# A change to a kernel

A Trainium2 kernel in raw Bass. Each change is traced through the code before it is run; then its result is given, and at the end why.

## The inputs

From the reference program:

~~~python
kernel_name = 'mk_perceiver_d2_seqx_r8_9d4441'
~~~

The reference program's inputs, by name, type and shape:

~~~text
x: float32 [128, 32, 128]
ctx_1024: float32 [128, 257, 128]
L0_xattn_Wk: float32 [128, 128]
L0_xattn_Wv: float32 [128, 128]
L0_xattn_bv: float32 [128]
L0_xattn_Wq: float32 [128, 128]
L0_xattn_bq: float32 [128]
L0_xattn_Wo: float32 [128, 128]
L0_xattn_bo: float32 [128]
L0_attn_Wq: float32 [128, 128]
L0_attn_bq: float32 [128]
L0_attn_Wk: float32 [128, 128]
L0_attn_bk: float32 [128]
L0_attn_Wv: float32 [128, 128]
L0_attn_bv: float32 [128]
L0_attn_Wpos: float32 [128, 128]
L0_attn_Wf: float32 [128, 128]
L0_attn_bf: float32 [128]
L0_attn_u: float32 [16, 8]
L0_attn_v: float32 [16, 8]
L0_attn_gamma: float32 [128]
L0_attn_beta: float32 [128]
L0_ffn_Wg: float32 [128, 8]
L0_ffn_alpha: float32 [8]
L0_ffn_ln_w: float32 [8, 128]
L0_ffn_ln_b: float32 [8, 128]
L0_ffn_fc1_w: float32 [8, 128, 512]
L0_ffn_fc1_b: float32 [8, 512]
L0_ffn_fc2_w: float32 [8, 512, 128]
L0_ffn_fc2_b: float32 [8, 128]
L1_xattn_Wq: float32 [128, 128]
L1_xattn_Wk: float32 [128, 128]
L1_xattn_Wv: float32 [128, 128]
L1_xattn_Wo: float32 [128, 128]
L1_xattn_bo: float32 [128]
L1_attn_w_q: float32 [128, 128]
L1_attn_w_k: float32 [128, 32]
L1_attn_w_v: float32 [128, 32]
L1_attn_w_o: float32 [128, 128]
L1_attn_norm_w: float32 [128]
L1_ffn_router_w: float32 [8, 128]
L1_ffn_w1: float32 [8, 128, 512]
L1_ffn_w2: float32 [8, 512, 128]
~~~

## The kernel

This version passes the check below. Parts that the changes do not touch are left out, as marked.

~~~python
from contextlib import ExitStack
import numpy as np
import concourse.bass as bass
from concourse import mybir
from concourse.alu_op_type import AluOpType as ALU
F32 = mybir.dt.float32
I32 = mybir.dt.int32
U32 = mybir.dt.uint32
ACT = mybir.ActivationFunctionType
AX = mybir.AxisListType
DS = bass.ds
P = 128
D = 128
SEQS, LEN = 128, 32
CTX = 257
B4 = P // LEN
TILES = SEQS // B4
HALF = TILES // 2
H, HD = 16, 8
G, H4 = 4, 4
KC = 86
# ... lines 22 to 36 left out
C_TRI, C_ONES = 288, 416
# ... lines 38 to 87 left out
        self.half, self.par, self.unroll = step + (p - stage) // unroll, (p - stage) % unroll, unroll
        self.two = self.par % 2
        self.known = isinstance(step, int)
        self.live = not self.known or 0 <= self.half < halves
# ... lines 92 to 96 left out
    def nth(self, each=1):
        return (self.n + 1) * each
    def nth_of_pair(self, each=1):
        return (self.half + 1) * each
    def past(self, back=1):
        return not self.known or self.n >= back
# ... lines 103 to 106 left out
    def before(self, back=1, each=1):
        return (self.n + 1 - back) * each
# ... lines 109 to 125 left out
class Tail:
# ... lines 127 to 129 left out
        self.x_new = m.sem(name + "_x_new")
# ... lines 131 to 172 left out
    def keep(self, dve, t):
        m, nc = self.m, self.m.nc
        dve.wait_ge(self.x_new, t.nth())
# ... lines 176 to 180 left out
    def pool_group(self, pool, g, t0, t1, negative, ratio):
# ... lines 182 to 186 left out
        rows, mul, neg = self.forms[-1], ALU.mult, negative[:, tiles]
# ... lines 188 to 229 left out
def setup_pass(m):
# ... lines 231 to 236 left out
    tail = Tail(m, "setup", [sinks(m, "z")])
# ... lines 238 to 241 left out
    with nc.Block() as block:
# ... lines 243 to 252 left out
        def _(pe):
# ... lines 254 to 260 left out
            for n, (vec, wt, row) in enumerate(bias):
# ... lines 262 to 265 left out
                mm(dst, ones_row, m.rows[0:1, row * D:(row + 1) * D], start=not vec, stop=True).then_inc(folded, 1)
# ... lines 267 to 270 left out
        def _(dve):
# ... lines 272 to 283 left out
            nc.vector.tensor_tensor(
                m.ptab[:, :, 1:1 + LEN].rearrange("p (h g) j -> p h g j", g=G),
                m.ps[5][:, 0:LEN].unsqueeze(1).unsqueeze(1).broadcast_to([P, H4, G, LEN]),
                c[:, C_M16:C_M16 + H].rearrange("p (g h) -> p h g", g=G).unsqueeze(3).broadcast_to(
                    [P, H4, G, LEN]), ALU.mult).then_inc(evac, 1)
# ... lines 289 to 297 left out
def cross_one_head(m):
# ... lines 299 to 305 left out
    tail = Tail(m, "p1", [sinks(m, "ln")])
    ident = m.const[:, C_ID:C_ID + P]
    ps = m.ps
    s0 = float(D) ** -0.5
    with ExitStack() as own, nc.Block() as block:
        sb = lambda n, shape: own.enter_context(nc.sbuf_tensor("p1_" + n, shape, F32))
        z, o, zT, qT, oT = sb("z", [P, 2, D]), sb("o", [P, 2, D]), sb("zT", [P, 2, P]), sb("qT", [P, 2, P]), sb("oT", [P, 2, P])
        prob = sb("prob", [P, 2, CTX])
        pT = sb("pT", [KC, 2, 3, P])
        xb = sb("xb", [P, 2, D])
        z2, z2T = sb("z2", [P, 2, D]), sb("z2T", [P, 2, P])
        nmax, total, recip = sb("nmax", [P, 2]), sb("total", [P, 4]), sb("recip", [P, 2])
# ... lines 318 to 336 left out
        def _(pe):
            def work(n, at):
# ... lines 339 to 350 left out
                if t.live:
                    pe.wait_ge(s["probs"], t.nth())
                    if t.past():
                        pe.wait_ge(s["pT"], t.before())
# ... lines 355 to 358 left out
                if t.live:
                    pe.wait_ge(s["oT"], t.nth())
                    if t.past():
                        pe.wait_ge(tail.x_new, t.before())
                    nc.tensor.matmul(ps[7][:, 0:D], oT[:, t.par, :], m.N0[:, :], start=True, stop=True).then_inc(s["y_ps"], 1)
# ... lines 364 to 366 left out
                if t.live:
                    pe.wait_ge(s["zT"], t.nth())
                    nc.tensor.matmul(ps[2][:, 0:P], m.M0[:, :], zT[:, t.par, :], start=True, stop=True).then_inc(s["q_ps"], 1)
# ... lines 370 to 374 left out
                if t.live:
                    pe.wait_ge(s["o"], t.nth())
                    if t.past():
                        pe.wait_ge(s["oT"], t.before())
                    nc.tensor.transpose(ps[1][:, 0:P], o[:, t.par, :], ident).then_inc(s["oT_ps"], 1)
# ... lines 380 to 382 left out
                if t.live:
                    pe.wait_ge(s["z"], t.nth())
                    nc.tensor.transpose(ps[0][:, 0:P], z[:, t.par, :], ident).then_inc(s["zT_ps"], 1)
                if t2.live:
                    pe.wait_ge(s["z2"], t2.nth())
                    nc.tensor.transpose(ps[0][:, P:2 * P], z2[:, t2.par, :], ident).then_inc(s["z2T_ps"], 1)
                t = at(4)
                if t.live:
                    pe.wait_ge(s["pT"], t.nth())
# ... lines 392 to 400 left out
                    last.then_inc(s["o_ps"], 1)
            each_step(STEPS, work)
        @block.scalar
        def _(act):
            def work(n, at):
# ... lines 406 to 418 left out
                if t.live:
                    act.wait_ge(s["maxed"], t.nth())
                    if t.past(2):
                        act.wait_ge(s["pT_ps"], t.before(2))
                        act.wait_ge(s["recip"], t.before(2))
# ... lines 424 to 429 left out
                if t.live:
# ... lines 431 to 433 left out
                    nc.scalar.activation(zT[:, t.par, :], ps[0][:, 0:P], ACT.Copy).then_inc(s["zT"], 1)
# ... lines 435 to 441 left out
                if t.live:
                    act.wait_ge(s["oT_ps"], t.nth())
                    if t.past(2):
                        act.wait_ge(s["y_ps"], t.before(2))
                    nc.scalar.activation(oT[:, t.par, :], ps[1][:, 0:P], ACT.Copy).then_inc(s["oT"], 1)
                t = at(4)
                if t.live:
                    act.wait_ge(s["o_ps"], t.nth())
                    act.wait_ge(s["recip"], t.nth())
                    if t.past(2):
                        act.wait_ge(s["oT_ps"], t.before(2))
                    nc.scalar.activation(o[:, t.par, :], ps[6][:, 0:D], ACT.Copy,
                                         scale=recip[:, t.par:t.par + 1]).then_inc(s["o"], 1)
            each_step(STEPS, work)
        @block.vector
        def _(dve):
            def work(n, at):
# ... lines 459 to 471 left out
                if t.live:
                    dve.wait_ge(s["pT_ps"], t.nth())
                    if t.past(2):
                        dve.wait_ge(s["o_ps"], t.before(2))
                    nc.vector.tensor_copy(pT[:85, t.par, 2, :], ps[5][:85, 2 * P:3 * P])
                    nc.vector.tensor_copy(pT[:KC, t.par, 0:2, :], ps[5][:KC, 0:2 * P]).then_inc(s["pT"], 1)
                    if t.past(2):
                        dve.wait_ge(s["o"], t.before(2))
                    nc.vector.reciprocal(recip[:, t.par:t.par + 1], total[:, t.par:t.par + 1]).then_inc(s["recip"], 1)
                t = at(6)
                if t.live:
                    dve.wait_ge(s["y_ps"], t.nth())
                    dve.wait_ge(s["xb"], t.nth())
                    nc.vector.tensor_tensor(m.X[:, t.cols()], ps[7][:, 0:D], xb[:, t.par, :],
                                            ALU.add).then_inc(tail.x_new, 1)
                    tail.dve(dve, t)
                t = at(7)
                if t.live:
                    dve.wait_ge(tail.pool_step, t.nth(tail.steps))
# ... lines 491 to 495 left out
        def _(pool):
            def work(n, at):
                t = at(4)
                if t.live:
                    if t.past(2):
                        pool.wait_ge(tail.x_new, t.before(2))
# ... lines 502 to 506 left out
                if t.live and t.past(RING):
                    pool.wait_ge(s["o_ps"], t.before(RING))
# ... lines 509 to 512 left out
def relative_scores(m):
# ... lines 514 to 516 left out
    FOUR, GROUPS = 4, LEN // 4
    with ExitStack() as own, nc.Block() as block:
        rows = own.enter_context(nc.sbuf_tensor("p3_rows", [P, 3, H4, FOUR, G, LEN], F32))
# ... lines 520 to 525 left out
        def _(pe):
            for q in range(GROUPS):
# ... lines 528 to 530 left out
                for k in range(FOUR):
# ... lines 532 to 536 left out
                    for g in range(G if i < LEN - 1 else 0):
                        strip, out = slice(32 * g, 32 * g + 32), bank_of(q, g)
# ... lines 539 to 543 left out
        def _(dve):
            for q in range(GROUPS):
                dve.wait_ge(done, q + 1)
                if q >= 3:
                    dve.wait_ge(stored[q % 3], 16 * H4 * (q // 3))
# ... lines 549 to 551 left out
        def _(act):
            for q in range(GROUPS):
                act.wait_ge(done, q + 1)
                if q >= 3:
                    act.wait_ge(stored[q % 3], 16 * H4 * (q // 3))
                for g in (2, 3):
                    nc.scalar.activation(evacuated(q, g), bank_of(q, g), ACT.Copy).then_inc(moved_a, 1)
        @block.sync
        def _(sp):
            for q in range(GROUPS):
                sp.wait_ge(moved, 2 * (q + 1))
                sp.wait_ge(moved_a, 2 * (q + 1))
                for h in range(H4):
                    sp.dma_start(m.bd_dram[:, h, q * FOUR:(q + 1) * FOUR, :],
                                 rows[:, q % 3, h].rearrange("p i g j -> p i (g j)")).then_inc(stored[q % 3], 16)
            for n in range(3):
# ... lines 568 to 575 stand in the diff
        self.m, self.tail, self.scaled = m, tail, layer == 0
        self.turned_ps, self.logit_ps, self.rank_ps = turned_ps, logit_ps, rank_ps
        self.count_ps = turned_ps[:, 0:E]
        self.o_done, self.zT_done = o_ps, zT_ps
        self.s = {n: m.sem(name + "_" + n) for n in (
            "loaded", "zT_ps", "zT", "logit_ps", "logits", "rev", "top", "sum", "carry", "rank_ps", "ranked", "prod",
# ... lines 582 to 584 left out
        T = self.GROUP
        self.zT = part("zT", [P, 2, 2 * P])
# ... lines 587 to 593 left out
        self.both, self.pairs, self.sums = (part(n, [P, 2, 2 + T, E]) for n in ("both", "pairs", "sums"))
# ... lines 595 to 602 left out
        self.full, self.before = part("full", [P, E, TILES]), part("before", [P, E, E])
# ... lines 604 to 607 left out
    def group_at(self, n, lag, span=1):
        k = n - self.READY - lag
        g, j = k // self.GROUP, k % self.GROUP
        return (g, j) if 0 <= g < TILES // self.GROUP and j < span else (None, None)
# ... lines 612 to 631 left out
        pool.wait_ge(self.s["dest"], TOPK)
    def pool_tail(self, pool, n):
        g, j = self.group_at(n, 1)
        if g is not None:
# ... lines 636 to 642 stand in the diff
            pool.wait_ge(s["x"], t + 1)
            m.nc.gpsimd.indirect_dma_start(
                m.xs_dram[:, :], bass.IndirectOffsetOnAxis(ap=self.slot[:, TOPK * t + k:TOPK * t + k + 1], axis=0),
                self.x[:, t, k, :], None).then_inc(self.scattered, 16)
    def pool_end(self, pool):
        pool.wait_ge(self.scattered, 16 * TOPK * TILES)
    def pe_turned_read(self, pe, n):
        k = n - 1 - self.READY - 2
        pairs = min(max(k // self.GROUP * 2 + min(k % self.GROUP + 1, 2), 0), TILES // 2)
        if pairs:
            pe.wait_ge(self.s["zT"], pairs)
    def pe_turn(self, pe, n):
        m, s = self.m, self.s
        g, j = self.group_at(n, 2, 2)
        if g is not None:
            pair = 2 * g + j
            if pair >= 1:
                pe.wait_ge(s["zT"], pair)
# ... lines 661 to 666 left out
    def pe_logits(self, pe, n):
        m, s = self.m, self.s
        g, j = self.group_at(n, 3, 2)
        if g is not None:
# ... lines 671 to 673 left out
            pe.wait_ge(s["zT"], pair + 1)
# ... lines 675 to 684 left out
    def pe_rank(self, pe, n):
        m, s = self.m, self.s
        g, j = self.group_at(n, 8)
        if g is not None:
# ... lines 689 to 695 left out
            tri, ones = m.const[:, C_TRI:C_TRI + P], m.const[:, C_ONES:C_ONES + P]
# ... lines 697 to 703 left out
    def pe_count(self, pe):
        s, groups = self.s, TILES // self.GROUP
        pe.wait_ge(s["carry"], groups + 1)
        pe.wait_ge(s["zT"], TILES // 2)
        self.m.nc.tensor.matmul(self.count_ps, self.m.const[:, C_ONES:C_ONES + P], self.carry[:, groups, :],
                                start=True, stop=True).then_inc(s["count_ps"], 1)
    def act_tags(self, act):
        m = self.m
        for k in range(TOPK):
            where = m.const[:, C_DEST:C_DEST + TOPK * TILES].rearrange("p (t k) -> p t k", k=TOPK)[:, :, k]
            m.nc.scalar.activation(self.x[:, :, k, D], where, ACT.Copy).then_inc(self.s["dest"], 1)
    def act_turned(self, act, n, newest):
        s = self.s
        g, j = self.group_at(n, 2, 2)
        if g is not None:
# ... lines 719 to 724 left out
            self.m.nc.scalar.activation(self.zT[:, pair % 2, :], self.turned_ps, ACT.Copy).then_inc(s["zT"], 1)
    def act_rows(self, act, n):
        m, s = self.m, self.s
        g, j = self.group_at(n, 1, 2)
        if g is not None:
            factor = m.RN if self.scaled else m.RZ
            for t in range(g * self.GROUP + 2 * j, g * self.GROUP + 2 * j + 2):
                act.wait_ge(self.tail.pool_step, self.tail.group_steps * g + self.tail.group_rows)
                m.nc.scalar.activation(
                    self.x[:, t, :, 0:D], m.X[:, t * D:(t + 1) * D].unsqueeze(1).broadcast_to([P, TOPK, D]),
# ... lines 735 to 741 stand in the diff
            self.m.nc.scalar.activation(self.slot[:, g * w:(g + 1) * w], self.slotf[:, g % 2, :], ACT.Copy).then_inc(s["slot"], 1)
    def act_gates(self, act):
        s = self.s
        act.wait_ge(s["slotf"], TILES // self.GROUP)
        self.m.nc.scalar.activation(self.ex[:, :], self.gap[:, :], ACT.Exp).then_inc(s["exp"], 1)
    def dve_begin(self, dve):
        m, nc, s, T = self.m, self.m.nc, self.s, self.GROUP
# ... lines 749 to 754 left out
        nc.vector.memset(m.job_expert[:, :], 0).then_inc(s["rev"], 1)
        dve.wait_ge(s["rev"], 6)
        dve.wait_ge(s["pad"], 1)
# ... lines 758 to 764 stand in the diff
                dve.wait_ge(self.o_done, weighed.nth())
            if g:
                dve.wait_ge(s["top"], self.TOP * g)
            products = self.logit_ps.rearrange("p (t e) -> p t e", e=E)
            if self.scaled:
                dve.wait_ge(self.tail.pool_step, self.tail.group_steps * (g + 1))
                ratio = self.ratio[:, g * self.GROUP:(g + 1) * self.GROUP].unsqueeze(2).broadcast_to([P, self.GROUP, E])
                self.m.nc.vector.tensor_tensor(self.logits[:, :, :], products, ratio, ALU.mult).then_inc(s["logits"], 1)
            else:
                self.m.nc.vector.tensor_copy(self.logits[:, :, :], products).then_inc(s["logits"], 1)
    def dve_choose(self, dve, n):
        s = self.s
        g, part = self.group_at(n, 5, 3)
        if g is None:
            return
        nc, T, top, now = self.m.nc, self.GROUP, self.TOP * g, g % 2
        tt, red = nc.vector.tensor_tensor, nc.vector.tensor_reduce
        each = lambda ap: ap.unsqueeze(2).broadcast_to([P, T, E])
        rev = self.rev[:, :].unsqueeze(1).broadcast_to([P, T, E])
        l, r, eq, at = self.logits[:, :, :], self.rest[:, :, :], self.same[:, :, :], self.spot[:, :]
        one, two = self.most[:, :, 0], self.most[:, :, 1]
        first, second = self.hots[:, g * T:(g + 1) * T, 0, :], self.hots[:, g * T:(g + 1) * T, 1, :]
        both, pairs, sums = self.both[:, now], self.pairs[:, now], self.sums[:, now]
# ... lines 788 to 809 left out
        if part == 2:
# ... lines 811 to 820 left out
            tt(sums[:, 2:2 + T, :], pairs[:, 2:2 + T, :], pairs[:, 0:T, :], ALU.add).then_inc(s["sum"], 1)
            dve.wait_ge(s["sum"], 2 * g + 2)
            dve.wait_ge(s["carry"], g + 1)
# ... lines 824 to 830 stand in the diff
        base = m.const[:, C_BASE:C_BASE + E].unsqueeze(1).broadcast_to([P, T, E])
        dve.wait_ge(s["rank_ps"], g + 1)
        if weighed.live:
            dve.wait_ge(self.o_done, weighed.nth())
        nc.vector.tensor_tensor(self.rank[:, :, :], self.rank_ps.rearrange("p (t e) -> p t e", e=E), base,
                                ALU.add).then_inc(s["ranked"], 1)
        dve.wait_ge(s["ranked"], g + 1)
        nc.vector.tensor_tensor(self.prod[:, :], self.hots[:, g * T:(g + 1) * T],
                                self.rank[:, :, :].unsqueeze(2).broadcast_to([P, T, TOPK, E]), ALU.mult).then_inc(s["prod"], 1)
        dve.wait_ge(s["prod"], g + 1)
        if g >= 2:
            dve.wait_ge(s["slot"], g - 1)
        nc.vector.tensor_reduce(self.slotf[:, g % 2, :], self.prod[:, :].rearrange("p t k e -> p (t k) e"), AX.X,
                                ALU.add).then_inc(s["slotf"], 1)
    def dve_table(self, dve):
# ... lines 846 to 849 left out
        count_i, full, before, job = self.count_i, self.full, self.before, self.job
# ... lines 851 to 855 left out
        nc.vector.reciprocal(m.gates[:, :, 0], den[:, :]).then_inc(s["step"], 1)
# ... lines 857 to 903 left out
def load_expert(m, eng, layer, e, done):
    part = slice(e * F, (e + 1) * F)
    eng.dma_start(m.w1[:, part], m.a[f"w1_{layer}"][:, part]).then_inc(done, 16)
    eng.dma_start(m.w2[:, part], m.a[f"w2_{layer}"][:, part]).then_inc(done, 16)
def self_attention(m, name, relative):
    nc, ps, c = m.nc, m.ps, m.const
    s = {n: m.sem(name + "_" + n) for n in (
        "z", "zT_ps", "zT", "qk_ps", "v_ps", "q_sum", "q", "k", "v", "scores", "summed", "maxed",
        "shifted", "probs", "pT", "o_ps", "recip", "o", "oT_ps", "oT", "y_ps", "xb", "zres", "ones",
        "experts_in", "b1_ps", "scaled", "negative")}
    bd_in = [m.sem(name + "_bd_in_a"), m.sem(name + "_bd_in_b")]
    tail = Tail(m, name, [sinks(m, "z")] + ([sinks(m, "ln")] if relative else []))
    ident = c[:, C_ID:C_ID + P]
    col = lambda n: m.cols[:, m.colidx[n]:m.colidx[n] + 1]
    scale = float(D if relative else HD) ** -0.5
    STEPS = TILES + Routing.AFTER
    quad = m.quad[:, :].rearrange("p (g n) -> p g n", g=G)
    zT_ps, oT_ps = ps[4][:, 0:P], ps[4][:, P:2 * P]
    q_ps, k_ps, q2_ps = ps[5][:, 0:P], ps[5][:, P:2 * P], ps[5][:, 2 * P:3 * P]
    v_ps, o_ps = ps[6], ps[7]
    y_ps = quad[:, 0, P:2 * P]
    FOLDS = range(36, 36 + E)
    with ExitStack() as own, nc.Block() as block:
        sb = lambda n, shape: own.enter_context(nc.sbuf_tensor(name + "_" + n, shape, F32))
# ... lines 928 to 934 stand in the diff
        o, oT, xb, zres = (sb(n, [P, 2, P]) for n in ("o", "oT", "xb", "zres"))
        negative = sb("negative", [P, TILES])
        routing = Routing(m, name + "_r", 0 if relative else 1, sb, own, tail, ps[4][:, 2 * P:4 * P], ps[7][:, 144:176],
                          ps[7][:, 192:224], s["o_ps"], s["zT_ps"])
# ... lines 939 to 945 left out
        rope = c[:, C_ROPE:C_ROPE + LEN].unsqueeze(1).broadcast_to([P, B4, LEN])
        by_seq = lambda ap: ap.rearrange("p (b i) -> p b i", i=LEN)
        by_head = lambda ap: ap.rearrange("p (n j) -> p n j", j=LEN)
        by_group = lambda ap: ap.rearrange("p (b g j) -> p g b j", b=B4, g=G)
        @block.sync
        def _(sp):
# ... lines 952 to 967 left out
            routing.sp_weights(sp)
            if relative:
                each_step(TILES + 2, work)
                sp.wait_ge(s["experts_in"], 16 * (2 * E + 4))
            routing.sp_gaps(sp)
        @block.tensor
# ... lines 974 to 987 stand in the diff
                            last = mm(quad[:, g, keys], q_all[rows, t.par, b], kT[rows, t.par, keys],
                                      start=True, stop=True, tile_position=(32 * g, 0))
                    last.then_inc(s["scores"], 1)
                t = at(1)
                if t.live:
                    pe.wait_ge(s["zT"], t.nth())
                    if t.past():
                        pe.wait_ge(s["q"], t.before())
# ... lines 996 to 1008 stand in the diff
                        pe.wait_ge(s["v"], t.before(1, H4))
# ... lines 1010 to 1016 stand in the diff
                        pe.wait_ge(s["summed"], at(3).nth())
                    mm(y_ps, oT[:, t.par, :], wo, start=True, stop=True).then_inc(s["y_ps"], 1)
                t = at(0)
                if t.live and t.past():
                    pe.wait_ge(s["zT"], t.before())
                routing.pe_turn(pe, n)
                if t.live:
                    pe.wait_ge(s["z"], t.nth())
                    nc.tensor.transpose(zT_ps, z[:, t.par, :], ident).then_inc(s["zT_ps"], 1)
# ... lines 1026 to 1028 left out
                routing.pe_rank(pe, n)
                routing.pe_logits(pe, n)
                if relative and n in FOLDS:
                    e = FOLDS.index(n)
                    pe.wait_ge(s["experts_in"], 16 * (2 * E + 4))
                    pe.wait_ge(s["v"], H4 * TILES)
# ... lines 1035 to 1038 left out
                if t.live:
                    pe.wait_ge(s["pT"], t.nth())
                    pe.wait_ge(s["v"], t.nth(H4))
                    for b in range(B4):
# ... lines 1043 to 1049 stand in the diff
            routing.pe_count(pe)
        @block.scalar
# ... lines 1052 to 1057 stand in the diff
                    if t.past(2):
# ... lines 1059 to 1070 stand in the diff
                    if t.past(2):
                        act.wait_ge(s["v_ps"], t.before(2))
                    four = by_seq(zT_ps).unsqueeze(2).broadcast_to([P, B4, H4, LEN])
                    if relative:
                        nc.scalar.activation(zT4[:, t.par], four, ACT.Identity, scale=col("gamma"),
                                             bias=col("beta")).then_inc(s["zT"], 1)
                    else:
                        nc.scalar.activation(zT4[:, t.par], four, ACT.Copy,
                                             scale=col("norm_w")).then_inc(s["zT"], 1)
                routing.act_turned(act, n, at(0))
                t = at(3)
                if t.live:
                    act.wait_ge(s["shifted"], t.nth())
# ... lines 1084 to 1102 stand in the diff
                        act.wait_ge(s["xb"], t.before(2))
                    nc.scalar.activation(zres[:, t.par, :], m.X[:, t.cols()], ACT.Identity, scale=m.RZ[:, t.cols(1)],
                                         bias=negative[:, t.cols(1)]).then_inc(s["zres"], 1)
                if relative and n - 1 in FOLDS:
# ... lines 1107 to 1109 left out
                    nc.scalar.activation(w, w, ACT.Copy, scale=m.ln_w[:, e:e + 1])
            routing.act_tags(act)
            each_step(STEPS, work)
            routing.act_gates(act)
            routing.gaps(act, range(E // 2, E))
        @block.vector
# ... lines 1116 to 1122 stand in the diff
            if relative:
                queries = q2_ps
                factor = c[:, C_M4G:C_M4G + H4].unsqueeze(1).unsqueeze(3).broadcast_to(four_heads)
            else:
# ... lines 1127 to 1132 stand in the diff
                        dve.wait_ge(s["zT_ps"], t.before(2))
                    normed(m, z[:, t.par, :], t, m.RN).then_inc(s["z"], 1)
                t = at(3)
                if t.live:
# ... lines 1137 to 1142 left out
                    else:
                        more = c[:, C_CAUSAL:C_CAUSAL + LEN].unsqueeze(1).unsqueeze(1).broadcast_to([P, G, B4, LEN])
# ... lines 1145 to 1153 left out
                if t.live:
                    dve.wait_ge(s["probs"], t.nth())
                    if t.past(2):
                        dve.wait_ge(s["o_ps"], t.before(2))
                    nc.vector.transpose(pT[:, t.par, :], prob[:, t.par, :]).then_inc(s["pT"], 1)
                t = at(1)
                if t.live:
                    dve.wait_ge(s["q_sum" if relative else "qk_ps"], t.nth())
                    if t.past(2):
                        dve.wait_ge(s["scores"], t.before(2))
                    nc.vector.tensor_tensor(q_all[:, t.par], by_seq(queries).unsqueeze(2).broadcast_to(four_heads),
# ... lines 1165 to 1190 stand in the diff
                                            bias_ps.rearrange("p (e f) -> p e f", f=FC),
                                            m.b1[:, :].rearrange("p (e f) -> p e f", f=FC), ALU.add).then_inc(s["scaled"], 1)
            routing.dve_begin(dve)
            each_step(STEPS, work)
            routing.dve_table(dve)
        @block.gpsimd
        def _(pool):
            def work(n, at):
                routing.pool_tail(pool, n)
                routing.pool_scatter(pool, n, 0)
                t = at(3)
                if t.live:
                    pool.wait_ge(s["maxed"], t.nth())
# ... lines 1204 to 1210 stand in the diff
                    if relative:
                        more = m.bA[:, :]
                    else:
                        pool.wait_ge(s["zres"], t.nth())
                        more = zres[:, t.par, :]
                    nc.gpsimd.tensor_tensor(xb[:, t.par, :], m.X[:, t.cols()], more, ALU.add).then_inc(s["xb"], 1)
                routing.pool_scatter(pool, n, 1)
            if not relative:
                minus = c[:, C_NEG:C_NEG + 1].broadcast_to([P, TILES])
# ... lines 1220 to 1222 left out
            routing.pool_begin(pool)
            each_step(STEPS, work)
            routing.pool_end(pool)
# ... lines 1226 to 1229 left out
def cross_many_heads(m):
    nc, ps, c = m.nc, m.ps, m.const
    LAST = 2 * P
    s = {n: m.sem("p6_" + n) for n in (
        "z", "zT_ps", "zT", "q_ps", "q", "kv_ps", "kv", "k_end", "scores", "most_a", "most_b", "exp_b", "pT_ps",
        "pT_a", "pT_b", "recip", "ends", "spread", "o_ps", "ended", "whole", "shared", "oT", "y_ps", "xb", "weighted")}
# ... lines 1236 to 1238 left out
    tail = Tail(m, "p6", [sinks(m, "z"), sinks(m, "rms")])
    ident = c[:, C_ID:C_ID + P]
# ... lines 1241 to 1244 left out
    o_ps, end_ps, share_ps, misc_ps = (ps[7][:, n * P:(n + 1) * P] for n in range(4))
    with ExitStack() as own, nc.Block() as block:
        sb = lambda n, shape: own.enter_context(nc.sbuf_tensor("p6_" + n, shape, F32))
        ctxT = sb("ctxT", [P, 2, B4, CTX])
        z, zT, oT, xb = (sb(n, [P, 2, P]) for n in ("z", "zT", "oT", "xb"))
# ... lines 1250 to 1254 left out
        pT = sb("pT", [P, 2, G, 2 * P])
        nm, total = (sb(n, [P, 2, G]) for n in ("nm", "total"))
        both = sb("both", [P, 2, 2, G])
# ... lines 1258 to 1265 left out
        def past(t, b, back):
            return t.past_unit(b, back, B4)
# ... lines 1268 to 1272 left out
        def _(sp):
            def work(at):
                t = at(0)
                if t.live:
                    if t.past(2):
                        sp.wait_ge(joined.x_new, t.before(2))
# ... lines 1279 to 1290 left out
        def _(pe):
            mm = nc.tensor.matmul
            def scores(t, b):
# ... lines 1294 to 1298 left out
                for g in range(G):
                    rows = slice(32 * g, 32 * g + 32)
# ... lines 1301 to 1322 left out
            def bank_read(at, b):
# ... lines 1324 to 1326 left out
                if b == 1 and at(2).live:
                    pe.wait_ge(s["zT"], at(2).nth())
                if b == 2 and at(2).live:
                    pe.wait_ge(s["q"], at(2).nth())
                if b == 3 and at(4).live:
                    pe.wait_ge(tail.x_new, at(4).nth())
# ... lines 1333 to 1336 left out
            def weigh(t, b):
# ... lines 1338 to 1344 left out
                last.then_inc(s["o_ps"], 1)
            def steps(at):
                cur, nxt, prev = at(3), at(2), at(4)
                for b in range(B4):
# ... lines 1349 to 1360 left out
                    if b == 0 and nxt.live:
                        pe.wait_ge(s["z"], nxt.nth())
                        nc.tensor.transpose(misc_ps, z[:, nxt.par, :], ident).then_inc(s["zT_ps"], 1)
                    if b == 1 and nxt.live:
                        mm(misc_ps, m.w["WqT_x"][:, :], zT[:, nxt.par, :], start=True, stop=True).then_inc(s["q_ps"], 1)
                    if b == 2 and prev.live:
                        pe.wait_ge(s["oT"], seq(prev, B4 - 1))
                        mm(misc_ps, oT[:, prev.par, :], m.w["WoT_x"][:, :], start=True, stop=True).then_inc(s["y_ps"], 1)
# ... lines 1369 to 1372 left out
        def _(act):
            def steps(at):
                cur = at(3)
                for b in range(B4):
                    if cur.live:
# ... lines 1378 to 1380 left out
                        if past(cur, b, 2):
                            act.wait_ge(s["recip"], seq(cur, b, 2))
# ... lines 1383 to 1390 left out
                    if t.live:
                        act.wait_ge(s["kv_ps"], seq(t, u))
                        if past(t, u, 8):
                            act.wait_ge(s["o_ps"], seq(t, u, 8))
                        nc.scalar.activation(kv[:, t.par, u, :].rearrange("p (k n) -> p k n", k=2)[:, :, 0:LAST], kv_ps,
                                             ACT.Copy).then_inc(s["kv"], 1)
                    t, u = near(at, b, -1)
                    if t.live:
                        act.wait_ge(s["pT_ps"], seq(t, u))
                        if past(t, u, 2):
                            act.wait_ge(s["o_ps"], seq(t, u, 2))
                        nc.scalar.activation(pT[:, u % 2, 0:2], turned_ps[0], ACT.Copy).then_inc(s["pT_a"], 1)
            over_tiles(act, 4, steps)
        @block.vector
        def _(dve):
            heads = c[:, C_M4G:C_M4G + H4]
            def finish(t, b):
                dve.wait_ge(s["o_ps"], seq(t, b))
# ... lines 1409 to 1414 left out
                nc.vector.tensor_tensor(whole[:, :], o_ps, ended[:, :], ALU.add).then_inc(s["whole"], 1)
                dve.wait_ge(s["whole"], seq(t, b))
                if past(t, b, 1):
                    dve.wait_ge(s["oT"], seq(t, b, 1))
                nc.vector.tensor_tensor(shared[:, :], whole[:, :], share_ps, ALU.mult).then_inc(s["shared"], 1)
                dve.wait_ge(s["shared"], seq(t, b))
                if b == 0 and t.past(2):
                    dve.wait_ge(s["y_ps"], t.before(2))
                nc.vector.tensor_reduce(oT[:, t.par, b * LEN:(b + 1) * LEN],
                                        shared[:, :].rearrange("p (h i) -> p i h", h=H4), AX.X, ALU.add).then_inc(s["oT"], 1)
# ... lines 1425 to 1431 left out
            def steps(at):
                cur, nxt, prev = at(3), at(2), at(4)
                for b in range(B4):
# ... lines 1435 to 1442 left out
                    if b == 1 and nxt.live:
# ... lines 1444 to 1446 left out
                        nc.vector.tensor_scalar(zT[:, nxt.par, :], misc_ps, s0, None, ALU.mult).then_inc(s["zT"], 1)
# ... lines 1448 to 1456 left out
                    if b == 3 and prev.live:
                        dve.wait_ge(s["y_ps"], prev.nth())
                        dve.wait_ge(s["xb"], prev.nth())
                        nc.vector.tensor_tensor(m.X[:, prev.cols()], misc_ps, xb[:, prev.par, :],
                                                ALU.add).then_inc(tail.x_new, 1)
# ... lines 1462 to 1464 left out
                    if t.live:
# ... lines 1466 to 1469 left out
                        nc.vector.reciprocal(both[:, u % 2, 0, :], total[:, u % 2, :]).then_inc(s["recip"], 1)
                        dve.wait_ge(s["pT_ps"], seq(t, u))
                        if past(t, u, 2):
                            dve.wait_ge(s["o_ps"], seq(t, u, 2))
                        nc.vector.tensor_copy(pT[:, u % 2, 2:4], turned_ps[1]).then_inc(s["pT_b"], 1)
# ... lines 1475 to 1480 left out
        def _(pool):
            mine = c[:, C_M4P:C_M4P + H4].unsqueeze(1).unsqueeze(3).broadcast_to([P, 2 * G, H4, HD])
            def steps(at):
                cur, nxt, prev = at(3), at(2), at(4)
                for b in range(B4):
# ... lines 1486 to 1494 left out
                    if b == 0 and t.live:
# ... lines 1496 to 1503 left out
                        nc.gpsimd.tensor_tensor(x, x, y2[:, 1, :], ALU.add).then_inc(joined.x_new, 1)
                    if b == 1 and prev.live:
                        if prev.past(2):
                            pool.wait_ge(tail.x_new, prev.before(2))
                        nc.gpsimd.tensor_tensor(xb[:, prev.par, :], m.X[:, prev.cols()], m.bX[:, :], ALU.add).then_inc(s["xb"], 1)
                    if done.live:
                        pool.wait_ge(s["recip"], seq(done, u))
                        pool.wait_ge(s["ends"], seq(done, u))
                        if past(done, u, 2):
                            pool.wait_ge(s["o_ps"], seq(done, u, 2))
                        nc.gpsimd.tensor_tensor(spread[:, u % 2],
                                                both[:, u % 2].rearrange("p k g -> p (k g)").unsqueeze(2).unsqueeze(3).broadcast_to(
                                                    [P, 2 * G, H4, HD]), mine, ALU.mult).then_inc(s["spread"], 1)
# ... lines 1517 to 1534 left out
def experts(m, name, layer):
    nc, ps = m.nc, m.ps
    s = {n: m.sem(name + "_" + n) for n in ("xT_ps", "xT", "w", "h_ps", "h", "aT", "y_ps", "y", "dest", "go")}
# ... lines 1538 to 1543 left out
    ident = m.const[:, C_ID:C_ID + P]
    biased = layer == 0
    with ExitStack() as own, nc.Block() as block:
        sb = lambda n, shape: own.enter_context(nc.sbuf_tensor(name + "_" + n, shape, F32))
# ... lines 1548 to 1586 left out
        def _(pe):
            held = []
            def work(at):
# ... lines 1590 to 1593 left out
                if t.live:
# ... lines 1595 to 1600 left out
                    last.then_inc(s["y_ps"], 1)
                t = at(1)
                if t.live:
# ... lines 1604 to 1606 left out
                    nc.tensor.transpose(ps[t.two][:, 0:P], x[:, t.par, 0:D], ident).then_inc(s["xT_ps"], 1)
# ... lines 1608 to 1673 left out
def combine(m, name):
    nc = m.nc
    GROUP = 4
    added = m.sem(name + "_added")
    y_in = [m.sem(name + f"_y_in{n}") for n in range(TILES // GROUP)]
    x_new, stored = m.sem(name + "_x_new"), m.sem(name + "_stored")
# ... lines 1680 to 1715 left out
def build(nc, a, out, upto=99):
    m = Chip()
    m.nc = nc
    with ExitStack() as ctx:
# ... lines 1720 to 1728 left out
        sb = lambda name, shape, dt=F32: ctx.enter_context(nc.sbuf_tensor("sb_" + name, shape, dt))
        m.six = ctx.enter_context(nc.psum_tensor("six", [P, 6 * 512], F32))
# ... lines 1731 to 1750 left out
        m.cols, m.rows = sb("cols", [P, len(COLS)]), sb("rows", [1, 3 * D])
# ... lines 1752 to 1815 left out
~~~

## The check

Each version is built for the chip and then run in the instruction-level simulator with its race detector on. The run must end, and the outputs must be finite and agree with the reference within bounds. A version can fail by a data race, a semaphore race, a deadlock, NaN or inf, wrong values, a read of memory that it has not written, or a refusal by the build. The simulator fills memory that was never written with NaN and refuses most reads of bytes that still belong to an earlier tile. The race detector takes semaphore waits and drains, with what follows from them, as order. Queue order serves between TensorE's matmuls and transposes, except in the row-tile case below; on another engine it does not order a compute instruction's write after an earlier compute instruction's read, whatever the distance. It also counts as data races, when nothing orders them, two engines on one PSUM bank and 32-partition quadrant, reads included; two matmuls from different row tiles of one tiling mode into one bank and quadrant; and two Pool instructions in which different Q7 cores both read or both write the same 16 partitions, the cores being counted from each operand's start partition. A wait on an engine's compute instruction covers its earlier compute instructions. Most reads of SBUF or PSUM bytes last written under another tensor's name are refused, padding included.

## Change 1, to the kernel above

~~~diff
--- before.py
+++ after.py
@@ -568,8 +568,8 @@
                 sp.wait_ge(stored[n], 16 * H4 * len(range(n, GROUPS, 3)))
 class Routing:
     GROUP = 4
-    READY = 8
-    AFTER = 18
+    READY = 9
+    AFTER = 19
     TOP = 12
     def __init__(self, m, name, layer, sb, own, tail, turned_ps, logit_ps, rank_ps, o_ps, zT_ps):
         nc = m.nc
@@ -636,7 +636,7 @@
             self.tail.pool_group(pool, g, g * self.GROUP, (g + 1) * self.GROUP, self.negative, self.ratio)
     def pool_scatter(self, pool, n, k):
         m, s = self.m, self.s
-        g, j = self.group_at(n, 9, self.GROUP)
+        g, j = self.group_at(n, 10, self.GROUP)
         if g is not None:
             t = g * self.GROUP + j
             pool.wait_ge(s["slot"], g + 1)
@@ -735,7 +735,7 @@
                     ACT.Identity, scale=factor[:, t:t + 1], bias=self.negative[:, t:t + 1]).then_inc(s["x"], 1)
     def act_slots(self, act, n):
         s = self.s
-        g, j = self.group_at(n, 9)
+        g, j = self.group_at(n, 10)
         if g is not None:
             w = TOPK * self.GROUP
             act.wait_ge(s["slotf"], g + 1)
@@ -758,7 +758,7 @@
         nc.vector.tensor_copy(self.pad[:, :, D], m.const[:, C_PAD:C_PAD + PADS]).then_inc(s["pad"], 1)
     def dve_logits(self, dve, n, weighed):
         s = self.s
-        g, j = self.group_at(n, 4)
+        g, j = self.group_at(n, 5)
         if g is not None:
             dve.wait_ge(s["logit_ps"], 2 * (g + 1))
             if weighed.live:
@@ -824,7 +824,7 @@
             tt(self.carry[:, g + 1, :], self.carry[:, g, :], sums[:, 1 + T, :], ALU.add).then_inc(s["carry"], 1)
     def dve_place(self, dve, n, weighed):
         s = self.s
-        g, j = self.group_at(n, 8)
+        g, j = self.group_at(n, 9)
         if g is None:
             return
         m, nc, T = self.m, self.m.nc, self.GROUP
@@ -928,7 +928,7 @@
         z, kT = (sb(n, [P, 2, P]) for n in ("z", "kT"))
         q_all = sb("q_all", [P, 2, B4, H4, LEN])
         zT4 = sb("zT4", [P, 2, B4, H4, LEN])
-        v_all = sb("v_all", [P, 2, B4 * G, H4, HD + 1])
+        v_all = sb("v_all", [P, 3, B4 * G, H4, HD + 1])
         bd = sb("bd", [P, 2, H * LEN])
         score, prob, pT = (sb(n, [P, 2, H * LEN]) for n in ("score", "prob", "pT"))
         mx, recip = sb("mx", [P, 2, H]), sb("recip", [P, 2, H])
@@ -974,14 +974,21 @@
         def _(pe):
             mm = nc.tensor.matmul
             def work(n, at):
+                t = at(6)
+                if t.live:
+                    pe.wait_ge(s["o"], t.nth())
+                    if at(1).live:
+                        pe.wait_ge(s["zT"], at(1).nth())
+                    routing.pe_turned_read(pe, n)
+                    nc.tensor.transpose(oT_ps, o[:, t.par, :], ident).then_inc(s["oT_ps"], 1)
                 t = at(3)
                 if t.live:
                     pe.wait_ge(s["q"], t.nth())
                     pe.wait_ge(s["k"], t.nth())
                     if t.past():
                         pe.wait_ge(s["summed"], t.before())
-                    if t.past(3):
-                        pe.wait_ge(tail.x_new, t.before(3))
+                    if t.past(4):
+                        pe.wait_ge(tail.x_new, t.before(4))
                     for b in range(B4):
                         for g in range(G):
                             rows, keys = slice(32 * g, 32 * g + 32), slice(b * LEN, (b + 1) * LEN)
@@ -996,13 +1003,6 @@
                         pe.wait_ge(s["k"], t.before())
                     mm(q_ps, wq, zT4[:, t.par, :, 0, :], start=True, stop=True)
                     mm(k_ps, wk, zT4[:, t.par, :, 0, :], start=True, stop=True).then_inc(s["qk_ps"], 1)
-                t = at(5)
-                if t.live:
-                    pe.wait_ge(s["o"], t.nth())
-                    if at(1).live:
-                        pe.wait_ge(s["zT"], at(1).nth())
-                    routing.pe_turned_read(pe, n)
-                    nc.tensor.transpose(oT_ps, o[:, t.par, :], ident).then_inc(s["oT_ps"], 1)
                 t = at(2)
                 if t.live:
                     if t.past():
@@ -1010,7 +1010,7 @@
                     for b in range(B4):
                         last = mm(v_ps[:, b * D:(b + 1) * D], zT4[:, t.par, b], wv, start=True, stop=True)
                     last.then_inc(s["v_ps"], 1)
-                t = at(5)
+                t = at(6)
                 if t.live:
                     pe.wait_ge(s["oT"], t.nth())
                     if at(3).live:
@@ -1043,7 +1043,7 @@
                         for g in range(G):
                             w, n = H4 * (HD + 1), b * G + g
                             last = mm(o_ps[b * LEN:(b + 1) * LEN, g * w:(g + 1) * w],
-                                      pT[:, t.par, n * LEN:(n + 1) * LEN], v_all[:, t.par, n],
+                                      pT[:, t.par, n * LEN:(n + 1) * LEN], v_all[:, t.n % 3, n],
                                       start=True, stop=True, tile_position=(0, b * LEN))
                     last.then_inc(s["o_ps"], 1)
             each_step(STEPS, work)
@@ -1052,6 +1052,12 @@
         def _(act):
             def work(n, at):
                 routing.act_slots(act, n)
+                t = at(6)
+                if t.live:
+                    act.wait_ge(s["oT_ps"], t.nth())
+                    if t.past(2):
+                        act.wait_ge(s["y_ps"], t.before(2))
+                    nc.scalar.activation(oT[:, t.par, :], oT_ps, ACT.Copy).then_inc(s["oT"], 1)
                 t = at(1)
                 if t.live and relative:
                     act.wait_ge(s["qk_ps"], t.nth())
@@ -1059,12 +1065,17 @@
                         act.wait_ge(s["scores"], t.before(2))
                     nc.scalar.activation(kT[:, t.par, :], k_ps, ACT.Identity, bias=col("bk_a")).then_inc(s["k"], 1)
                     nc.scalar.activation(q2_ps, q_ps, ACT.Identity, bias=m.bqu[:, 0:1]).then_inc(s["q_sum"], 1)
-                t = at(5)
-                if t.live:
-                    act.wait_ge(s["oT_ps"], t.nth())
-                    if t.past(2):
-                        act.wait_ge(s["y_ps"], t.before(2))
-                    nc.scalar.activation(oT[:, t.par, :], oT_ps, ACT.Copy).then_inc(s["oT"], 1)
+                t = at(2)
+                if t.live:
+                    act.wait_ge(s["v_ps"], t.nth())
+                    act.wait_ge(s["ones"], 4)
+                    if t.past(3):
+                        act.wait_ge(s["o_ps"], t.before(3))
+                    for h in range(H4):
+                        rows = slice(h * LEN, (h + 1) * LEN)
+                        nc.scalar.activation(v_all[rows, t.n % 3, :, h, 0:HD],
+                                             v_ps[rows, :].rearrange("p (n h d) -> p n h d", h=H4, d=HD)[:, :, h, :],
+                                             ACT.Copy).then_inc(s["v"], 1)
                 t = at(0)
                 if t.live:
                     act.wait_ge(s["zT_ps"], t.nth())
@@ -1084,19 +1095,8 @@
                     if t.past(2):
                         act.wait_ge(s["pT"], t.before(2))
                     nc.scalar.activation(prob[:, t.par, :], score[:, t.par, :], ACT.Exp, scale=scale).then_inc(s["probs"], 1)
-                t = at(2)
-                if t.live:
-                    act.wait_ge(s["v_ps"], t.nth())
-                    act.wait_ge(s["ones"], 3)
-                    if t.past(2):
-                        act.wait_ge(s["o_ps"], t.before(2))
-                    for h in range(H4):
-                        rows = slice(h * LEN, (h + 1) * LEN)
-                        nc.scalar.activation(v_all[rows, t.par, :, h, 0:HD],
-                                             v_ps[rows, :].rearrange("p (n h d) -> p n h d", h=H4, d=HD)[:, :, h, :],
-                                             ACT.Copy).then_inc(s["v"], 1)
                 routing.act_rows(act, n)
-                t = at(3)
+                t = at(4)
                 if t.live and not relative:
                     act.wait_ge(s["negative"], 2)
                     if t.past(2):
@@ -1116,7 +1116,7 @@
         def _(dve):
             nc.vector.memset(v_all[:, :, :, :, :], 0.0).then_inc(s["ones"], 1)
             dve.wait_ge(s["ones"], 1)
-            for par in range(2):
+            for par in range(3):
                 nc.vector.tensor_copy(v_all[:, par, :, :, HD], c[:, C_M4P:C_M4P + H4].unsqueeze(1).broadcast_to(
                     [P, B4 * G, H4])).then_inc(s["ones"], 1)
             four_heads = [P, B4, H4, LEN]
@@ -1127,6 +1127,19 @@
                 queries = q_ps
                 factor = c[:, C_QROPE:C_QROPE + P].rearrange("p (h i) -> p h i", h=H4).unsqueeze(1).broadcast_to(four_heads)
             def work(n, at):
+                t = at(5)
+                if t.live:
+                    dve.wait_ge(s["o_ps"], t.nth())
+                    if t.past(2):
+                        dve.wait_ge(s["oT_ps"], t.before(2))
+                    heads = o_ps[:, 0:H * (HD + 1)].rearrange("p (h n) -> p h n", n=HD + 1)
+                    nc.vector.reciprocal(recip[:, t.par, :], heads[:, :, HD]).then_inc(s["recip"], 1)
+                    dve.wait_ge(s["recip"], t.nth())
+                    nc.vector.tensor_tensor(o[:, t.par, :].rearrange("p (h d) -> p h d", d=HD), heads[:, :, 0:HD],
+                                            recip[:, t.par, :].unsqueeze(2).broadcast_to([P, H, HD]),
+                                            ALU.mult).then_inc(s["o"], 1)
+                routing.dve_logits(dve, n, at(5))
+                routing.dve_place(dve, n, at(5))
                 t = at(0)
                 if t.live:
                     if t.past(2):
@@ -1165,26 +1178,13 @@
                                             factor, ALU.mult).then_inc(s["q"], 1)
                     if not relative:
                         nc.vector.tensor_tensor(by_seq(kT[:, t.par, :]), by_seq(k_ps), rope, ALU.mult).then_inc(s["k"], 1)
-                t = at(5)
+                t = at(6)
                 if t.live:
                     dve.wait_ge(s["y_ps"], t.nth())
                     dve.wait_ge(s["xb"], t.nth())
                     nc.vector.tensor_tensor(m.X[:, t.cols()], y_ps, xb[:, t.par, :], ALU.add).then_inc(tail.x_new, 1)
                     tail.keep(dve, t)
                 routing.dve_choose(dve, n)
-                t = at(4)
-                if t.live:
-                    dve.wait_ge(s["o_ps"], t.nth())
-                    if t.past(2):
-                        dve.wait_ge(s["oT_ps"], t.before(2))
-                    heads = o_ps[:, 0:H * (HD + 1)].rearrange("p (h n) -> p h n", n=HD + 1)
-                    nc.vector.reciprocal(recip[:, t.par, :], heads[:, :, HD]).then_inc(s["recip"], 1)
-                    dve.wait_ge(s["recip"], t.nth())
-                    nc.vector.tensor_tensor(o[:, t.par, :].rearrange("p (h d) -> p h d", d=HD), heads[:, :, 0:HD],
-                                            recip[:, t.par, :].unsqueeze(2).broadcast_to([P, H, HD]),
-                                            ALU.mult).then_inc(s["o"], 1)
-                routing.dve_logits(dve, n, at(4))
-                routing.dve_place(dve, n, at(4))
                 if relative and n == FOLDS[-1] + 1:
                     dve.wait_ge(s["b1_ps"], E)
                     nc.vector.tensor_tensor(m.bias[:, :].rearrange("p (e f) -> p e f", e=E)[:, :, D:D + FC],
@@ -1204,7 +1204,7 @@
                     sc = by_head(score[:, t.par, :])
                     nc.gpsimd.tensor_tensor(sc, sc, mx[:, t.par, :].unsqueeze(2).broadcast_to([P, H, LEN]),
                                             ALU.subtract).then_inc(s["shifted"], 1)
-                t = at(4)
+                t = at(5)
                 if t.live:
                     if t.past(2):
                         pool.wait_ge(tail.x_new, t.before(2))
~~~

### Trace

**Step 1, the diff in order.**
- `READY` 8→9 and `AFTER` 18→19: every `group_at` moves one step later; `STEPS` = 32+19 = 51.
- `pool_scatter` and `act_slots` lag 9→10, `dve_logits` 4→5, `dve_place` 8→9.
- `v_all` gets 3 slots, adding 16·4·9·4 = 2304 bytes per partition.
- PE: the `o` transpose goes to the front with `at(6)`. The scores wait becomes `t.before(4)`. The y matmul uses `at(6)`. The weigh reads slot `t.n % 3`.
- ACT: the `oT` copy goes first with `at(6)`. The v copies move before `at(0)`, with `ones` 4 and `o_ps` `before(3)`. `zres` uses `at(4)`.
- DVE: the ones column is written for 3 slots. The `o` block, `dve_logits` and `dve_place` go to the front with `at(5)`. `x_new` uses `at(6)`.
- Pool: `xb` uses `at(5)`.

**Step 2, v_all slots.** The memset and three copies give `ones` = 4, which matches `act.wait_ge(s["ones"], 4)`. Tile 3 reuses slot 0 after `o_ps` reaches `before(3)` = 1, so the weigh of tile 0 has finished. Middle tile 20 uses slot 2 after count 18, that is tile 17, also slot 2. `t.n` is an attribute, and the local `n` that shadows the step in the weigh loop does not disturb it. The slots are sound.

**Step 3, routing schedule.** With READY 9:
- `pe_logits` runs at steps 12+4g and 13+4g.
- `dve_logits` runs at 14+4g, ahead of `dve_choose` at 14, 15 and 16+4g.
- `pe_rank` runs at 17+4g and `dve_place` at 18+4g.
- Slots come at 19+4g and scatters at 19..22+4g.

For g=7 the last scatter is at step 50, the last of 51 steps. The next `dve_logits` (18+4g) waits for `top`. No group is lost.

**Step 4, can the new order deadlock?** In step n DVE first waits for `o_ps` of tile n-5, which PE issues at the end of step n-1. PE's front transpose waits for `o` of tile n-6, from DVE step n-1, and for `zT` of tile n-1, from ACT step n-1. ACT's front `oT` copy needs that transpose, which precedes PE's y. ACT's v copies need `v_ps` from PE `at(2)`, issued before PE's `at(0)` transpose. The `summed` wait of y concerns tile n-3, whose scores PE issued earlier in the step. No cycle appears in the printed lines.

**Step 5, o_ps overwrite.** PE weighs tile n-4 at the end of step n, over bytes that DVE reads for tile n-5 in its own step n. The old wait for `o` of tile n-5 is gone from PE step n. The weigh waits for `pT` of its tile. The stage line of that DVE block is left out. If it is `at(4)`, as the weigh's pairing suggests, DVE issues `pT` after the front `o` block, and that wait covers the reads.

**Step 6, y_ps overwrite.** Does every y matmul follow the DVE read of the previous y? DVE reads `y_ps` of tile n-7 in its step n-1, in the `at(6)` block that increments `tail.x_new`. PE writes tile n-6 in step n. While `at(3)` is live, PE waits `tail.x_new` for `t.before(4)`, which is n-3+1-4 = n-6 increments, so tile n-7 is covered. First case, step 7: t.n = 4, the wait is for 1, and tile 0 has been read. Middle case, step 20: the wait is for 14, covering tile 13 before y of tile 14. `if t.past(4)` holds exactly when a previous y exists. That part is right.

**Step 7, the drain steps for y_ps.** At step 35, `at(3)` is tile 32 and not live, so the `x_new` wait is not issued. PE then runs `at(6)`, tile 29:
- `pe.wait_ge(s["o"], 30)`: tile 29's `o` is in DVE step 34, at the front. DVE's read of y tile 28 comes later in that step, so it is not covered.
- `pe_turned_read`: k = 35-1-9-2 = 23, pairs = 12. Pair 11 was copied by ACT in step 32.
- `pe.wait_ge(s["oT"], 30)`: ACT step 35. Before it `act_slots` (g=4) waits `slotf` 5, from `dve_place` in DVE step 34, again in front of the `x_new` block. ACT step 34 waits on Pool, among others for the `pool_step` of group 6 and, where `not relative`, for `xb` of tile 28. Pool's `xb` of tile 28 follows `x_new` of tile 26, and group 6 needs only tiles 24 to 27.
- `if at(3).live` is false, so `summed` is not waited for.

Could PE step 34 have covered it? Its `summed` wait is for tile 31 and its `pT` wait for tile 30. With `pT` at `at(4)`, both come from DVE step 34 before the `at(6)` block. `pe_rank`, `pe_logits` and `pe_turn` issue no matmul or transpose at step 34 (33/37, 33/36, 32/35); their waits there, for `logits` and `ranked`, are met in front of DVE's `at(6)` block.

So nothing printed orders `tensor_tensor(m.X..., y_ps, ...)` of tile 28 before `mm(y_ps, oT[...])` of tile 29. In the old order the `o` block stood after `x_new` in DVE's step. PE's wait for `o` of tile n-5 therefore covered the read in the drain too, and the move has taken that away. Steps 36 and 37 lack the `x_new` wait in the same way.

**Step 8, bank 7 in the drain.** Do `pe_logits` writes also meet the DVE read of `o_ps`? While tiles start, `pe.wait_ge(s["z"], t.nth())` covers DVE's front block, since z follows it. Step 36 is group 6, j=0. DVE reads `o_ps` of tile 31 in step 36, while PE has waited only for `o` of tile 30 before it writes `logit_ps` in the same bank. The printed waits in `pe_logits` are for `zT`, and ACT copied pair 12 in step 35. Some lines of `pe_logits` are left out, so this is a second, less certain place.

**Step 9, remaining places.** The `zres` and `xb` stages moved together: ACT's `at(4)` waits `xb` `before(2)`, and Pool's `at(5)` waits `zres` of its own tile. `oT_ps` in bank 4 is written after ACT's `zT` of tile n-1. The added instructions keep their former engines and, apart from the slot `t.n % 3` of the v copies, their former operands. Whether 2304 bytes more fit cannot be formed from the printed lines.

**Step 10, weighing.** The steady state looks guarded by `before(4)`, the `z` wait and the `pT` wait. The drain is not. From step 35 the y matmul overwrites, in the same bank and quadrants, what DVE may still be reading, with no semaphore path between them. The race detector needs only the missing order, even where timing would give right values. The forecast is a data race on `y_ps`, with bank 7 at step 36 as a possible second.

Verdict before the run: it fails with a data race (chance of passing: 10 in 100).

### Result

The version failed with a data race.

~~~text
PsumBankConflict: PSUM bank conflict (core 0): PE WRITE(six) and the earlier DVE READ(six) both use PSUM bank 0, partitions 0-31, and nothing orders them: the earlier instruction is DVE instruction #917 and engine PE is only synchronized with DVE instructions through #916.
Prior Instruction I-8336 : DVE TensorTensor wait:S[p4_xb]>=29 out=[dt.float32@sb_X_set+3584:[[4096, 128], [1, 128]]] in=[dt.float32@six_set+128:[[3072, 128], [1, 128]], dt.float32@p4_xb_set:[[256, 128], [1, 128]]] op=AluOpType.add  update:S[p4_x_new]++1
Current Instruction I-6225 :  PE Matmult wait:S[p4_oT]>=30 out=[dt.float32@six_set+128:[[3072, 128], [1, 128]]] in=[dt.float32@sb_w_Wf_set:[[128, 128], [1, 128]], dt.float32@p4_oT_set+128:[[256, 128], [1, 128]]] start_tensor_calc=True stop_tensor_calc=True tile_size=(128, 128) tile_position=(0, 0)  update:S[p4_y_ps]++1
~~~

## Trying a fix

Step 7 found this. The DVE add waiting `p4_xb` 29 reads `y_ps` of tile 28; the PE matmul waiting `p4_oT` 30 writes tile 29. PE knows DVE through #916, not #917. Step 8's bank 7 gap at step 36 is mended too.

~~~diff
--- before.py
+++ after.py
@@ -1016,4 +1016,6 @@
                     if at(3).live:
                         pe.wait_ge(s["summed"], at(3).nth())
+                    if t.past():
+                        pe.wait_ge(tail.x_new, t.before())
                     mm(y_ps, oT[:, t.par, :], wo, start=True, stop=True).then_inc(s["y_ps"], 1)
                 t = at(0)
@@ -1027,4 +1029,6 @@
                 if t.n <= TILES and t.past():
                     pe.wait_ge(s["o"], t.before())
+                if at(5).live:
+                    pe.wait_ge(s["o"], at(5).nth())
                 routing.pe_rank(pe, n)
                 routing.pe_logits(pe, n)
~~~

At step 35 the y matmul now waits for `x_new` 29, so tile 28's read is done; steps 36 and 37 follow alike. The `o` wait covers tile 31's read before the bank 7 logits. DVE produces both counts from PE work issued earlier, so no cycle appears. The added waits take no memory. A fault in left-out lines, or in the other attention layer, remains the main risk. Chance of passing: 85 in 100.

The patched version passed the check.

The run confirms that the patched version has no reported race; it was not run on a chip. The `x_new` wait cures the `y_ps` fault and repeats order already there while `at(3)` is live. The `o` wait was not tested alone, and "is mended too" claimed more than the printed lines bear out. The patch's own context prints `if t.n <= TILES and t.past(): pe.wait_ge(s["o"], t.before())` in front of `pe_rank` and `pe_logits`. The line that sets its `t` is left out. With `at(0)` it would ask for `o` of tile n-1, which PE's later work must feed, so it would block. With `at(4)`, the stage of the weigh below it, it asks for n-4 increments up to step 36, the same count and the same steps as the added wait. Then there was no gap in bank 7, and the added `o` wait changes nothing.

## Why change 1 failed

One PSUM bank and quadrant needs order between two engines, reads included; the check sets this rule. Before the change DVE's `o` block followed its `x_new` add, so PE's wait for `o` covered the previous read in the drain too.

A chip could be harmed. The PSUM page of the Trainium skill says that a TensorE write and a VectorE read on one bank and quadrant at once raise `PSUM_COLLISION` and return wrong data, and an early write would also replace a sum not yet read. The chip case is not run.

The trace in hindsight. The forecast of a data race was right, and step 7 decided it by naming both instructions' tiles and the step. Recounted: 35-1-9-2 = 23 gives 12 pairs, and at step 20 `t.before(4)` of tile 17 gives 14.

Steps 5 and 7 took the stage of the `pT` block from left-out lines; the message bears out the missing order at step 35, though not the stage itself. Two sentences of the trace fail if the `o` wait in the patch's context belongs to `at(4)`. Step 5 says that the wait for `o` of tile n-5 "is gone from PE step n", but this line still makes it, before the weigh. Step 8 says that at step 36 PE "has waited only for `o` of tile 30", but the line asks for 32 increments, which covers tile 31. The stage rests on a left-out line, and the runs do not settle it: the failing run reported one pair, in bank 0, and the patch added both waits at once.

To carry over. When a pipeline stage is delayed and a producer's block moves ahead of another read on its engine, recheck each wait that covered that read, in the drain steps too, where a wait inside an `if t.live` of an earlier stage is no longer issued.
